# A change to a kernel

A Trainium2 kernel in raw Bass. Each change is traced through the code before it is run; then its result is given, and at the end why.

## The inputs

The reference program's inputs, by name, type and shape:

~~~text
x: float32 [2, 128, 256]
ctx_1024: float32 [2, 2048, 128]
mask_BxS2_bf1: bool [2, 2048]
L0_xattn_Wq: float32 [256, 2048]
L0_xattn_Wk: float32 [128, 1024]
L0_xattn_Wv: float32 [128, 1024]
L0_xattn_Wo: float32 [2048, 256]
L0_attn_w_qkv: float32 [256, 768]
L0_attn_w_out: float32 [256, 256]
L0_attn_q_gain: float32 [16]
L0_ffn_router_weight: float32 [8, 256]
L0_ffn_router_bias: float32 [8]
L0_ffn_gate_up_proj: float32 [8, 256, 512]
L0_ffn_gate_up_proj_bias: float32 [8, 512]
L0_ffn_down_proj: float32 [8, 256, 256]
L0_ffn_down_proj_bias: float32 [8, 256]
~~~

## The kernel

This version passes the check below. Parts that the changes do not touch are left out, as marked.

~~~python
import concourse.bass as bass
from concourse import mybir
from contextlib import ExitStack
import math
def perceiver_block(nc, x, ctx, mask, Wq, Wk, Wv, Wo, w_qkv, w_out, q_gain, router_w, router_b,
                    gate_up, gate_up_bias, down, down_bias, rope, out):
    f32, i32, f32r, bf16, u8 = mybir.dt.float32, mybir.dt.int32, mybir.dt.float32r, mybir.dt.bfloat16, mybir.dt.uint8
    ALU, ACT, AX = mybir.AluOpType, mybir.ActivationFunctionType, mybir.AxisListType
    P = 128
    B, T, D = x.shape
    KEYS, DV = ctx.shape[1], ctx.shape[2]
    DC = D // P
    H = Wq.shape[1] // P
    G = Wk.shape[1] // P
    KB = KEYS // P
    PAIRS = B * G
    SH = 16
    SD = D // SH
    E, TWO_I = gate_up.shape[0], gate_up.shape[2]
    IC = TWO_I // 2 // P
    SCALE = 1.0 / math.sqrt(P)
# ... lines 22 to 25 left out
    ALPHA, LIMIT = 1.702, 7.0
    es = ExitStack()
    with es:
# ... lines 29 to 31 left out
        def sb(name, shape, dt, over=None):
            n = size(dt)
            for s in shape[1:]:
                n *= s
            n = (n + 31) // 32 * 32
            if over is None:
                offset = at["next"]
                at["next"] += n
            else:
                offset = over["next"]
                over["next"] += n
                assert over["next"] <= over["end"], name
            return nc.alloc_sbuf_tensor_at(name, shape, dt, offset=offset)
# ... lines 45 to 58 left out
        gain_b = sb("gain_b", [P, SH], f32)
        rope_s = sb("rope_s", [P, 2, SD], f32)
        router_wT = sb("router_wT", [P, DC, E], f32)
        router_bb = sb("router_bb", [P, E], f32)
        gu_biasT = sb("gu_biasT", [P, IC, 2, E], f32)
# ... lines 64 to 98 left out
        qp = sb("qp", [P, PAIRS * 2 * P], f32, o)
# ... lines 100 to 104 left out
        wo_s = sb("wo_s", [P, H, D], f32, o)
        o = r_sm()
        wk_s = sb("wk_s", [P, G * P], f32, o)
        wv_s = sb("wv_s", [P, G * P], f32, o)
        wkT = sb("wkT", [P, G, P], f32, o)
        wvT = sb("wvT", [P, G, P], f32, o)
# ... lines 111 to 113 left out
        qT = sb("qT", [P, 2, 2 * B * T], f32, o)
        mask_u8 = sb("mask_u8", [P, B, KEYS], u8, o)
        h0 = sb("h0", [P, B, D], f32, o)
        hT0 = sb("hT0", [P, DC, B * T], f32, o)
        gu_bias = sb("gu_bias", [E, TWO_I], f32, o)
        router_s = sb("router_s", [E, D], f32, o)
        EA, DA = 3, 2
        o = r_late()
        gu_a = sb("gu_a", [P, EA, DC, TWO_I], f32, o)
        down_a = sb("down_a", [P, DA, IC, D], f32, o)
        o = r_p()
# ... lines 125 to 134 stand in the diff
        def per_row(name, shape, dt, piece, skip):
            out_ = []
            for b in range(B):
                o = r_ctx((2 * piece + b) * part + skip)
                out_.append(sb(f"{name}{b}", [P] + shape, dt, o))
                assert o["next"] <= r_ctx()["next"] + (2 * piece + b + 1) * part, name
            return out_
        qkz = per_row("qkz", [3, D], f32, 0, 0)
        qkT = per_row("qkT", [6, P], f32, 0, 3072)
        v1 = per_row("v1", [D], f32, 0, 6144)
        h1 = per_row("h1", [D], f32, 0, 7168)
        sq = per_row("sq", [2 * D], f32, 1, 0)
        res = per_row("res", [D], f32, 1, 0)
        hT1 = per_row("hT1", [DC * P], f32, 1, 2048)
        even = per_row("even", [2, SH // 2, SD], f32, 1, 3072)
        rot_a = per_row("rot_a", [2, SH // 2, SD], f32, 1, 4096)
        rot_b = per_row("rot_b", [2, SH // 2, SD], f32, 1, 5120)
        y1 = per_row("y1", [D], f32, 1, 6144)
        yT = per_row("yT", [DC * P], f32, 1, 7168)
        sm1 = per_row("sm1", [SH, P], f32, 2, 0)
        p1T = per_row("p1T", [2, 4, P], f32, 3, 0)
        x1 = per_row("x1", [D], f32, 3, 4096)
        x2 = per_row("x2", [D], f32, 3, 5120)
        hT2 = per_row("hT2", [DC, T], f32, 3, 6144)
        cmp_a = per_row("cmp_a", [E, E], f32, 3, 7168)
        cmp_b = per_row("cmp_b", [E, E], f32, 3, 7424)
        gatesT = per_row("gatesT", [P], f32, 3, 7680)
        norm_s = per_row("norm_s", [4, 2 * SH], f32, 0, 7168)
        stat_s = sb("stat_s", [P, B, 4, SH], f32)
        lg = per_row("lg", [E], f32, 1, 1024)
        top = per_row("top", [8], f32, 1, 1056)
        gap = per_row("gap", [4], f32, 1, 1088)
        rank = per_row("rank", [E], f32, 1, 1120)
        pick = per_row("pick", [2, E], f32, 1, 1152)
        gates = per_row("gates", [2, E], f32, 1, 1216)
        assert at["next"] <= nc.sbuf_usable_end, at
        ps = es.enter_context(nc.psum_tensor("ps", [P, 8 * 512], f32))
        def bank(k, n=512):
            return ps[:, 512 * k:512 * k + n]
        x_in, wk_in, ctx_in, mask_in = sem("x_in"), sem("wk_in"), [sem(f"ctx_in{b}") for b in range(B)], sem("mask_in")
        wq_in = [sem(f"wq_in{i}") for i in range(4)]
        wv_in, wo_in, small_in = sem("wv_in"), sem("wo_in"), sem("small_in")
# ... lines 177 to 184 left out
        scores_ready, scores_drained, nb_ready, exps = sem("scores_ready"), sem("scores_drained"), sem("nb_ready"), sem("exps")
        pT_ready, hi_ready, lo_ready = sem("pT_ready"), sem("hi_ready"), sem("lo_ready")
        u_ready, u_copied, proj_ready, proj_added = sem("u_ready"), sem("u_copied"), sem("proj_ready"), sem("proj_added")
# ... lines 188 to 206 left out
        def pair_loop(eng, body):
            body(0, 0)
            body(1, 1)
            with eng.Fori(1, G // 2) as two:
                body(two * 2, 2)
                body(two * 2 + 1, 3)
            for m in range(G, PAIRS + 2):
                body(m, m)
        def wait_above(eng, s, value, at_value):
            if at_value > 0:
                eng.wait_ge(s, value)
        def live(p):
            return 0 <= p < PAIRS
        def norm_count(n, b):
            return b if n == 0 else B + 2 * b + n - 1
        def norm_stats(dve, n, b, src):
# ... lines 223 to 227 left out
            dve.tensor_scalar(ln_ve[:, n, b:b + 1], ln_mv[:, n, b, 1:2], LN_EPS, None, ALU.add).then_inc(ln_var, 1)
        def norm_root(pool, n, b):
            k = norm_count(n, b)
            pool.wait_ge(ln_var, k + 1)
            pool.tensor_tensor(ln_rs[:, n, b:b + 1], ln_ve[:, n, b:b + 1], minus_half[:, 0:1], ALU.pow).then_inc(ln_rstd, 1)
        def norm_apply(dve, n, b, src, dst):
            k = norm_count(n, b)
# ... lines 235 to 270 stand in the diff
                pool.memset(qkz[b][:, :, :], 0.0).then_inc(s_("qkz_clear"), 1)
# ... lines 272 to 280 stand in the diff
                act.activation(dst, src, ACT.Copy).then_inc(s_(done), 1)
            if name == "hT1":
                copy_out("hT1_pe", hT1[b][:, :], bank(A_BANK, DC * P), "hT1_ready")
            elif name == "qk":
                act.wait_ge(s_("qk_pe"), b + 1)
                act.activation(sq[b][:, :], bank(B_BANK), ACT.Square).then_inc(s_("squares"), 1)
            elif name == "v":
                copy_out("v_pe", v1[b][:, :], bank(A_BANK, D), "v_ready")
            elif name == "qkTa":
                copy_out("qkTa_pe", qkT[b][:, 0:4, :], bank(A_BANK), "qkTa_ready")
            elif name == "qkTb":
                copy_out("qkTb_pe", qkT[b][:, 4:6, :], bank(B_BANK, 2 * P), "qkTb_ready")
            elif name[0] == "S":
                g = int(name[1])
                act.wait_ge(s_("self_nb"), 4 * b + g + 1)
                for n in range(4 * g, 4 * g + 4):
                    last = act.activation(sm1[b][:, n, :], sm1[b][:, n, :], ACT.Exp, bias=stat_s[:, b, 1, n:n + 1],
                                          accum_out=stat_s[:, b, 2, n:n + 1])
                last.then_inc(s_("self_exp"), 1)
            elif name in ("T0", "T2"):
# ... lines 301 to 304 left out
                act.activation(p1T[b][:, 0, :, :], bank(A_BANK), ACT.Copy).then_inc(s_("pT_act"), 1)
            elif name == "yT":
                copy_out("yT_pe", yT[b][:, :], bank(A_BANK, DC * P), "yT_ready")
            elif name == "hT2":
                copy_out("hT2_pe", hT2[b][:, :, :], bank(A_BANK, DC * P), "hT2_ready")
# ... lines 310 to 320 stand in the diff
            if b == B - 1:
                act.wait_ge(out_stored, 16 * B)
        def newton(dve, b, k):
            y, s, u = norm_s[b][:, 2, :], norm_s[b][:, 1, :], norm_s[b][:, 0, :]
            dve.wait_ge(s_("root_y"), 4 * b + k + 1)
            dve.scalar_tensor_tensor(out=u, in0=y, scalar=-0.5, in1=y, op0=ALU.mult, op1=ALU.mult).then_inc(s_("root_u"), 1)
            dve.wait_ge(s_("root_u"), 6 * b + 2 * k + 1)
            dve.tensor_tensor(u, u, s, ALU.mult).then_inc(s_("root_u"), 1)
            dve.wait_ge(s_("root_u"), 6 * b + 2 * k + 2)
            dve.scalar_tensor_tensor(out=y, in0=u, scalar=1.5, in1=y, op0=ALU.add, op1=ALU.mult).then_inc(s_("root_y"), 1)
        def dve_step(dve, name, b):
# ... lines 332 to 340 stand in the diff
                norm_apply(dve, 1, b, x1[b][:, :], h1[b][:, :])
            elif name == "qk":
                dve.wait_ge(s_("squares"), b + 1)
                dve.tensor_reduce(norm_s[b][:, 0, :], sq[b][:, :].rearrange("p (h d) -> p h d", d=SD), AX.X, ALU.add).then_inc(s_("norm_a"), 1)
                dve.wait_ge(s_("norm_a"), b + 1)
                dve.tensor_scalar(norm_s[b][:, 1, :], norm_s[b][:, 0, :], UNIT_EPS, None, ALU.add).then_inc(s_("norm_sums"), 1)
                dve.wait_ge(s_("norm_sums"), b + 1)
                dve.tensor_scalar(norm_s[b][:, 2, :].bitcast(i32), norm_s[b][:, 1, :].bitcast(i32), -0.5, ROOT_BITS,
                                  ALU.mult, ALU.add).then_inc(s_("root_y"), 1)
# ... lines 350 to 384 stand in the diff
                dve.wait_ge(s_("self_scores"), 4 * b + g + 1)
                for r in range(4):
                    n = 4 * g + r
                    last = dve.tensor_tensor_reduce(sm1[b][:, n, :], bank(A_BANK + g % 2)[:, r * P:(r + 1) * P], causal[:, :],
                                                    1.0, CAUSAL, ALU.add, ALU.max, stat_s[:, b, 0, n:n + 1])
                last.then_inc(s_("self_max"), 1)
                dve.wait_ge(s_("self_max"), 4 * b + g + 1)
                dve.tensor_scalar(stat_s[:, b, 1, 4 * g:4 * g + 4], stat_s[:, b, 0, 4 * g:4 * g + 4], -1.0, None, ALU.mult)\
                    .then_inc(s_("self_nb"), 1)
            elif name in ("T1", "T3"):
# ... lines 395 to 398 left out
                dve.tensor_copy(p1T[b][:, 1, :, :], bank(A_BANK).rearrange("p (h t) -> p h t", t=P)).then_inc(s_("pT_dve"), 1)
            elif name == "y":
# ... lines 401 to 404 left out
                y_v = bank(B_BANK, D).rearrange("p (c g r d) -> p c g r d", c=2, g=4, r=2)
                l_v = stat_s[:, b, 3, :].rearrange("p (g c r) -> p c g r", c=2, r=2)
                o_v = y1[b][:, :].rearrange("p (c g r d) -> p c g r d", c=2, g=4, r=2)
                for c in range(2):
                    for r in range(2):
                        last = dve.tensor_tensor(o_v[:, c, :, r, :], y_v[:, c, :, r, :],
                                                 l_v[:, c, :, r:r + 1].broadcast_to([P, 4, SD]), ALU.mult)
                last.then_inc(s_("y_ready"), 1)
# ... lines 413 to 418 stand in the diff
                norm_apply(dve, 2, b, x2[b][:, :], h1[b][:, :])
            elif name == "router":
                dve.wait_ge(s_("router_ready"), b + 1)
                dve.tensor_tensor(lg[b][:, :], bank(B_BANK, E), router_bb[:, :], ALU.add).then_inc(s_("lg"), 1)
                dve.wait_ge(s_("lg"), b + 1)
                dve.max(top[b][:, :], lg[b][:, :]).then_inc(s_("top"), 1)
                l_e = lg[b][:, :].unsqueeze(2).broadcast_to([P, E, E])
                l_j = lg[b][:, :].unsqueeze(1).broadcast_to([P, E, E])
                dve.tensor_tensor(cmp_a[b][:, :, :], l_j, l_e, ALU.is_gt)
                dve.tensor_tensor(cmp_b[b][:, :, :], l_j, l_e, ALU.is_equal).then_inc(s_("cmp"), 1)
                dve.wait_ge(s_("top"), b + 1)
                dve.tensor_tensor(gap[b][:, 0:1], top[b][:, 1:2], top[b][:, 0:1], ALU.subtract).then_inc(s_("gap"), 1)
            elif name == "rank":
                dve.wait_ge(s_("cmp"), b + 1)
                dve.tensor_tensor(cmp_b[b][:, :, :], cmp_b[b][:, :, :], lower[:, :, :], ALU.mult).then_inc(s_("before"), 1)
                dve.wait_ge(s_("before"), b + 1)
                dve.tensor_tensor(cmp_a[b][:, :, :], cmp_a[b][:, :, :], cmp_b[b][:, :, :], ALU.add).then_inc(s_("above"), 1)
                dve.wait_ge(s_("above"), b + 1)
                dve.tensor_reduce(rank[b][:, :], cmp_a[b][:, :, :], AX.X, ALU.add).then_inc(s_("ranked"), 1)
            elif name == "weigh":
                dve.wait_ge(s_("gap_exp"), b + 1)
                dve.tensor_scalar(gap[b][:, 2:3], gap[b][:, 1:2], 1.0, None, ALU.add).then_inc(s_("gap_one"), 1)
                dve.wait_ge(s_("ranked"), b + 1)
                dve.tensor_scalar(pick[b][:, 0, :], rank[b][:, :], 1.0, gap[b][:, 1:2], ALU.is_equal, ALU.mult).then_inc(s_("second"), 1)
                dve.wait_ge(s_("gap_one"), b + 1)
                dve.reciprocal(gap[b][:, 3:4], gap[b][:, 2:3]).then_inc(s_("gap_inv"), 1)
                dve.wait_ge(s_("second"), b + 1)
                dve.scalar_tensor_tensor(out=pick[b][:, 1, :], in0=rank[b][:, :], scalar=0.0, in1=pick[b][:, 0, :],
                                         op0=ALU.is_equal, op1=ALU.add).then_inc(s_("both"), 1)
                dve.wait_ge(s_("gap_inv"), b + 1)
                dve.wait_ge(s_("both"), b + 1)
                dve.tensor_scalar(gates[b][:, 0, :], pick[b][:, 1, :], gap[b][:, 3:4], None, ALU.mult)
                dve.tensor_scalar(gates[b][:, 1, :], pick[b][:, 1, :], gap[b][:, 3:4], 0.5, ALU.mult, ALU.mult).then_inc(s_("gates_ready"), 1)
            elif name == "gT":
                dve.wait_ge(s_("gatesT"), b + 1)
                dve.tensor_copy(gatesT[b][0:E, :], ps[0:E, 512 * A_BANK:512 * A_BANK + P]).then_inc(s_("gatesT_copied"), 1)
            elif name == "bias":
                dve.wait_ge(s_("bias_ready"), b + 1)
# ... lines 457 to 483 stand in the diff
                    if e == 0:
# ... lines 485 to 497 stand in the diff
            elif name == "qk":
                if b == 0:
                    pe.wait_ge(attn_w_in, 32)
                else:
                    pe.wait_ge(s_("res_init"), b)
                pe.wait_ge(s_("hT1_ready"), b + 1)
                for c in range(DC):
                    mm = pe.matmul(bank(B_BANK), hT1[b][:, c * P:(c + 1) * P], w_qkv_s[:, c, 0:2 * D], start=(c == 0), stop=(c == DC - 1))
                mm.then_inc(s_("qk_pe"), 1)
            elif name == "v":
                for c in range(DC):
                    mm = pe.matmul(bank(A_BANK, D), hT1[b][:, c * P:(c + 1) * P], w_qkv_s[:, c, 2 * D:3 * D], start=(c == 0), stop=(c == DC - 1))
                mm.then_inc(s_("v_pe"), 1)
            elif name in ("qkTa", "qkTb"):
                pe.wait_ge(s_("qk_final"), b + 1)
                if name == "qkTa":
                    pe.wait_ge(s_("v_ready"), b + 1)
                for n in range(4) if name == "qkTa" else range(4, 6):
                    dst = bank(A_BANK if n < 4 else B_BANK)[:, n % 4 * P:(n % 4 + 1) * P]
                    mm = pe.transpose(dst, qkz[b][:, n // DC, n % DC * P:(n % DC + 1) * P], ident[:, :])
                mm.then_inc(s_(name + "_pe"), 1)
            elif name[0] == "S":
                g = int(name[1])
                rows = slice(32 * g, 32 * g + 32)
                if g == 0:
                    pe.wait_ge(s_("qkTa_ready"), b + 1)
                    pe.wait_ge(s_("qkTb_ready"), b + 1)
# ... lines 525 to 531 left out
            elif name[0] == "T":
# ... lines 533 to 536 left out
                else:
                    pe.wait_ge(s_("pT_act") if g % 2 else s_("pT_dve"), 2 * b + (g - 1) // 2 + 1)
# ... lines 539 to 541 left out
            elif name[0] == "Y":
                g = int(name[1])
                pe.wait_ge(s_("pT_dve") if g % 2 else s_("pT_act"), 2 * b + g // 2 + 1)
# ... lines 545 to 551 left out
            elif name == "yT":
                pe.wait_ge(s_("y_ready"), b + 1)
                for c in range(DC):
                    mm = pe.transpose(bank(A_BANK)[:, c * P:(c + 1) * P], y1[b][:, c * P:(c + 1) * P], ident[:, :])
                mm.then_inc(s_("yT_pe"), 1)
            elif name == "proj":
                pe.wait_ge(s_("yT_ready"), b + 1)
                for c in range(DC):
                    mm = pe.matmul(bank(B_BANK, D), yT[b][:, c * P:(c + 1) * P], w_out_s[:, c, :], start=(c == 0), stop=(c == DC - 1))
                mm.then_inc(s_("self_proj"), 1)
            elif name == "hT2":
                pe.wait_ge(ln_out, norm_count(2, b) + 1)
                for c in range(DC):
                    mm = pe.transpose(bank(A_BANK)[:, c * P:(c + 1) * P], h1[b][:, c * P:(c + 1) * P], ident[:, :])
                mm.then_inc(s_("hT2_pe"), 1)
            elif name == "router":
                pe.wait_ge(s_("hT2_ready"), b + 1)
                for c in range(DC):
                    mm = pe.matmul(bank(B_BANK, E), hT2[b][:, c, :], router_wT[:, c, :], start=(c == 0), stop=(c == DC - 1))
                mm.then_inc(s_("router_ready"), 1)
            elif name == "gT":
                pe.wait_ge(s_("gates_ready"), b + 1)
                pe.transpose(ps[0:E, 512 * A_BANK:512 * A_BANK + P], gates[b][:, 0, :], ident[:, :]).then_inc(s_("gatesT"), 1)
            elif name == "bias":
                pe.wait_ge(s_("gatesT_copied"), b + 1)
                pe.matmul(bank(B_BANK, D), gatesT[b][0:E, :], down_b[:, :], start=True, stop=True).then_inc(s_("bias_ready"), 1)
            elif name == "expert":
                n = b
                if n < B * E:
                    row, e = n // E, n % E
                    if row == 0:
                        pe.wait_ge(gu_in[e], 16)
# ... lines 584 to 598 stand in the diff
                    o = n - 2
                    row, e = o // E, o % E
# ... lines 601 to 611 stand in the diff
        @block.sync
        def _(sp):
            sp.dma_start(xt[:, :, :], x.rearrange("b t d -> t b d")).then_inc(x_in, 16)
            sp.dma_start(wk_s[:, :], Wk).then_inc(wk_in, 16)
            ctx_v = ctx.rearrange("b (k p) d -> p b k d", p=P)
            for b in range(B):
# ... lines 618 to 638 left out
            sp.wait_ge(pT_ready, G * PAIRS)
# ... lines 640 to 645 left out
        def _(pool):
# ... lines 647 to 676 left out
            s, v = evacuated(("qp", G - 1))
            pool.wait_ge(s, v)
            split_q(0, 0, 0)
            split_q(1, 1, 1)
            with pool.Fori(1, G // 2) as two:
                split_q(two * 2, 0, 2)
                split_q(two * 2 + 1, 1, 3)
            for m in range(G, PAIRS):
# ... lines 685 to 693 stand in the diff
            for k, task in enumerate(prep):
                kind, n = task
                if k >= 8:
                    s, v = evacuated(prep[k - 8])
                    pe.wait_ge(s, v)
# ... lines 699 to 740 left out
                elif kind == "small":
                    pe.wait_ge(small_in, 16 * 6)
# ... lines 743 to 752 left out
            def body(m, a):
                par = a % 2
                for i in range(8):
                    if live(a):
# ... lines 757 to 759 left out
                        wait_above(pe, scores_drained, 8 * m + i - 1, 8 * a + i - 1)
                        dst = bank(i % 2)
# ... lines 762 to 781 left out
                    if live(a - d):
                        b = (a - d) // G
# ... lines 784 to 793 left out
                    if i == 6 and live(a - 2):
                        b = (a - 2) // G
                        pe.wait_ge(u_copied, m - 1)
                        for h in range(2):
                            w = wprime_v[:, bass.ds((m - 2 - G * b) * (2 * D) + h * D, D)]
                            mm = pe.matmul(bank(6 + a % 2)[:, h * D:(h + 1) * D], u_s[:, h * P:(h + 1) * P], w, start=True, stop=True)
                        mm.then_inc(proj_ready, 1)
# ... lines 801 to 807 stand in the diff
            act.dma_start(gu_bias[:, :], gate_up_bias).then_inc(small_in, 16)
            act.dma_start(router_s[:, :], router_w).then_inc(small_in, 16)
            act.dma_start(router_bb[:, :], router_b.partition_broadcast(P)).then_inc(small_in, 16)
            act.dma_start(gain_b[:, :], q_gain.partition_broadcast(P)).then_inc(small_in, 16)
            act.dma_start(rope_s[:, :, :], rope).then_inc(small_in, 16)
            act.dma_start(down_b[:, :], down_bias).then_inc(small_in, 16)
            for k, task in enumerate(prep):
# ... lines 815 to 817 left out
                if kind == "ctx":
                    if n % 4 == 0:
                        act.wait_ge(ctx_in[n // 4], 16)
                    act.activation(ctx_hi[:, 4 * n:4 * n + 4, :], ctx_s[:, 4 * n:4 * n + 4, :], ACT.Copy).then_inc(ctx_rounded, 1)
# ... lines 822 to 833 left out
                act.activation(o_, bk, ACT.Copy).then_inc(prep_act, 1)
            act.wait_ge(ctx_split, 8)
            def body(m, a):
                for i in range(8):
                    d = 1 if i >= 2 else 2
                    t = (i - 2) % 8
                    if live(a - d):
                        act.wait_ge(pT_ready, 8 * m + i - 9)
                        act.activation(pT_hi[:, t % 4, :], bank(4 + t % 2), ACT.Copy).then_inc(hi_ready, 1)
                    if i == 4 and live(a - 2):
                        act.wait_ge(u_ready, m - 1)
                        act.activation(u_s[:, :], bank(6 + a % 2, 2 * P), ACT.Copy).then_inc(u_copied, 1)
                    if i % 2 == 1:
                        d, h, half = (0, 0, (i - 5) // 2) if i >= 5 else (1, 1, (i - 1) // 2)
                        if live(a - d):
                            par, c = (a - d) % 2, 2 * h + half
                            act.wait_ge(nb_ready, 2 * (m - d) + h + 1)
                            act.activation(probs[:, par, h, half * 1024:(half + 1) * 1024],
                                           scores[:, h, half * 1024:(half + 1) * 1024], ACT.Exp,
                                           bias=neg_max[:, par, h:h + 1], scale=SCALE,
# ... lines 854 to 860 stand in the diff
            dve.memset(att_acc[:, :, :, :], 0.0).then_inc(acc_clear, 1)
            dve.wait_ge(x_in, 16)
            for b in range(B):
                norm_stats(dve, 0, b, xt[:, b, :])
            for b in range(B):
                norm_apply(dve, 0, b, xt[:, b, :], h0[:, b, :])
            for k, task in enumerate(prep):
# ... lines 868 to 871 left out
                if kind == "ctx":
# ... lines 873 to 877 left out
                    if n == 3:
                        dve.wait_ge(mask_in, 16)
                        dve.tensor_scalar(mask_bias[:, :, :], mask_u8[:, :, :], 1.0, MASKED, ALU.subtract, ALU.mult).then_inc(mask_ready, 1)
# ... lines 881 to 883 left out
                if kind == "small":
                    dve.tensor_copy(gu_biasT[:, :, :, :].rearrange("p a b c -> p (a b c)"), bk[:, 0:4 * E]).then_inc(acc_clear, 1)
# ... lines 886 to 891 left out
                elif kind == "qp":
                    for b in range(B):
                        last = dve.tensor_copy(qp[:, (b * G + n) * 2 * P:(b * G + n + 1) * 2 * P].rearrange("p (h t) -> p h t", h=2),
                                               bk.rearrange("p (h b t) -> p h b t", h=2, b=B)[:, :, b, :])
                    last.then_inc(prep_dve, 1)
# ... lines 897 to 903 left out
            def add_head(m, a, h):
                b, par = (a - 2) // G, a % 2
                if h == 0:
                    dve.wait_ge(proj_ready, m - 1)
                    wait_above(dve, proj_added, m - 2, a - 2)
                    dve.wait_ge(inv_ready, m - 1)
                last = dve.scalar_tensor_tensor(out=att_acc[:, b, h, :], in0=bank(6 + a % 2)[:, h * D:(h + 1) * D],
                                                scalar=head_inv[:, par, h:h + 1], in1=att_acc[:, b, h, :],
                                                op0=ALU.mult, op1=ALU.add)
                if h == 1:
                    last.then_inc(proj_added, 1)
            def body(m, a):
                for i in range(8):
# ... lines 917 to 920 left out
                    if live(a):
                        dve.wait_ge(scores_ready, 8 * m + i + 1)
                        wait_above(dve, exps, 4 * m + i // 2 - 3, 4 * a + i // 2 - 3)
                        wait_above(dve, scores_drained, 8 * m + i, 8 * a + i)
# ... lines 925 to 928 left out
                    if live(a):
                        b, h, par = a // G, i // 4, a % 2
                        keys = slice((i % 4) * 512, (i % 4 + 1) * 512)
                        dve.tensor_tensor_reduce(scores[:, h, keys], bank(i % 2), mask_bias[:, b, keys], 1.0,
                                                 row_max[:, par, i - 1:i] if i % 4 else -MASKED,
                                                 ALU.add, ALU.max, row_max[:, par, i:i + 1]).then_inc(scores_drained, 1)
                        if i % 4 == 3:
                            dve.wait_ge(scores_drained, 8 * m + i + 1)
                            dve.tensor_scalar(neg_max[:, par, h:h + 1], row_max[:, par, i:i + 1], -SCALE, None,
                                              ALU.mult).then_inc(nb_ready, 1)
                    if i == 6 and live(a - 1):
                        par = (a - 1) % 2
                        dve.wait_ge(exps, 4 * m)
                        dve.tensor_reduce(head_sum[:, par, :], row_sum[:, par, :].rearrange("p (h two) -> p h two", two=2),
                                          AX.X, ALU.add).then_inc(sums_ready, 1)
                        dve.wait_ge(sums_ready, m)
                        dve.reciprocal(head_inv[:, par, :], head_sum[:, par, :]).then_inc(inv_ready, 1)
                    if i == 7 and live(a - 2):
# ... lines 947 to 953 stand in the diff
_OUTS = [((2, 128, 256), 'float32')]
def _rope_table(tokens=128, width=16, base=10000.0):
    import numpy as _np
    half = width // 2
    freq = _np.float32(base) ** (-_np.arange(half, dtype=_np.float32) / _np.float32(half))
# ... lines 959 to 961 left out
def kernel(**inputs):
# ... lines 963 to 968 left out
    for name in _INS + ['rope']:
        a = _rope_table() if name == 'rope' else _np.ascontiguousarray(inputs[name])
# ... lines 971 to 981 left out
~~~

## The check

Each version is built for the chip and then run in the instruction-level simulator with its race detector on. The run must end, and the outputs must be finite and agree with the reference within bounds. A version can fail by a data race, a semaphore race, a deadlock, NaN or inf, wrong values, a read of memory that it has not written, or a refusal by the build. The simulator fills memory that was never written with NaN and refuses most reads of bytes that still belong to an earlier tile.

## Change 1, to the kernel above

~~~diff
--- before.py
+++ after.py
@@ -125,10 +125,11 @@
         gu_b = sb("gu_b", [P, E - EA, DC, TWO_I], f32, o)
         down_b_ = sb("down_b_", [P, E - DA, IC, D], f32, o)
         o = r_sm()
+        gate_r = sb("gate_r", [P, 2, IC * T], f32, o)
+        up_r = sb("up_r", [P, 2, IC * T], f32, o)
         gate_s = sb("gate_s", [P, 2, IC * T], f32, o)
+        up_c = sb("up_c", [P, 2, IC * T], f32, o)
         tanh_s = sb("tanh_s", [P, 2, IC * T], f32, o)
-        up_c = sb("up_c", [P, 2, IC * T], f32, o)
-        up_1 = sb("up_1", [P, 2, IC * T], f32, o)
         glu_s = sb("glu_s", [P, 2, IC * T], f32, o)
         act_s = sb("act_s", [P, 2, IC * T], f32, o)
         part = KB * P * 4
@@ -235,36 +236,69 @@
             dve.wait_ge(ln_rstd, k + 1)
             dve.tensor_scalar(dst, src, ln_mv[:, n, b, 0:1], ln_rs[:, n, b:b + 1], ALU.subtract, ALU.mult).then_inc(ln_out, 1)
         s_ = {name: sem(name) for name in (
-            "qkz_clear", "up_min", "up_ready", "qk_pe", "squares", "self_nb", "self_exp", "self_pT",
-            "self_y", "pT_act", "gap", "gap_exp", "gate_min", "tanh_ready", "res_added", "root_y", "root_u",
-            "att_sum", "x1_ready", "norm_a", "norm_sums", "norm_gain", "normed", "rotated", "qk_final",
-            "self_scores", "self_max", "pT_dve", "self_inv", "y_ready", "self_proj", "x2_ready",
-            "router_ready", "lg", "top", "cmp", "before", "above", "ranked", "gap_one", "second", "gap_inv",
-            "both", "gates_ready", "gatesT", "gatesT_copied", "bias_ready", "res_init", "gu_pe", "glu",
-            "down_ready", "act_ready", "hT1_pe", "hT1_ready", "v_pe", "v_ready", "qkTa_ready", "qkTb_ready",
-            "yT_pe", "yT_ready", "hT2_pe", "hT2_ready", "qkTa_pe", "qkTb_pe",)}.__getitem__
+            "root_y", "norm_gain", "qkz_clear", "normed", "rotated", "qk_final", "qk_pe", "squares",
+            "self_nb", "self_exp", "self_pT", "self_y", "pT_act", "gap", "gap_exp", "gate_min",
+            "tanh_ready", "gu_pe", "act_ready", "res_added", "root_u", "att_sum", "x1_ready", "norm_a",
+            "norm_sums", "self_scores", "self_max", "pT_dve", "self_inv", "y_ready", "self_proj",
+            "x2_ready", "router_ready", "lg", "top", "cmp", "before", "above", "ranked", "gap_one",
+            "second", "gap_inv", "both", "gates_ready", "gatesT", "gatesT_copied", "bias_ready", "res_init",
+            "glu", "down_ready", "gate_raw", "up_raw", "up_clip", "hT1_pe", "hT1_ready", "v_pe", "v_ready",
+            "qkTa_ready", "qkTb_ready", "yT_pe", "yT_ready", "hT2_pe", "hT2_ready", "qkTa_pe", "qkTb_pe",)}.__getitem__
         A_BANK, B_BANK = 2, 3
+        def down_bank(n):
+            return 6 + n % 2 if n else A_BANK
         def run_steps(eng, step, steps):
             for name, n in steps:
                 step(eng, name, n)
         SELF_0 = [
-            ("x1", "dve", 0), ("h1", "dve", 1), ("hT1", "pe", 2), ("hT1", "act", 3), ("qk", "pe", 4), ("qk", "act", 5),
-            ("v", "pe", 5), ("v", "act", 6), ("qk", "dve", 7), ("inv1", "dve", 8), ("inv2", "dve", 9), ("unit", "dve", 10),
-            ("rope", "dve", 11), ("qkTa", "pe", 12), ("qkTa", "act", 13), ("qkTb", "pe", 13), ("qkTb", "act", 14),
-            ("S0", "pe", 15), ("S0", "dve", 16), ("S0", "act", 17), ("S1", "pe", 17), ("S1", "dve", 18), ("S1", "act", 19),
-            ("S2", "pe", 19), ("S2", "dve", 20), ("S2", "act", 21), ("S3", "pe", 21), ("S3", "dve", 22), ("S3", "act", 23),
-            ("T0", "pe", 23), ("T0", "act", 24), ("T1", "pe", 25), ("Y0", "pe", 26), ("T1", "dve", 26), ("T2", "pe", 27),
-            ("Y1", "pe", 28), ("T2", "act", 28), ("T3", "pe", 29), ("Y2", "pe", 30), ("T3", "dve", 30), ("Y3", "pe", 31),
-            ("y", "dve", 32), ("yT", "pe", 33), ("yT", "act", 34), ("proj", "pe", 35), ("proj", "dve", 36), ("h2", "dve", 38),
-            ("hT2", "pe", 39), ("hT2", "act", 40), ("router", "pe", 41), ("router", "dve", 42), ("rank", "act", 43),
-            ("rank", "dve", 43), ("weigh", "dve", 44), ("gT", "pe", 45), ("gT", "dve", 46), ("bias", "pe", 47), ("bias", "dve", 48)]
+            ("x1", "dve", 0), ("x1b", "dve", 1), ("stats1", "dve", 2), ("h1", "dve", 4), ("hT1", "pe", 5), ("hT1", "act", 6),
+            ("qk", "pe", 7), ("qk", "act", 8), ("v", "pe", 8), ("v", "act", 9), ("qk", "dve", 10), ("inv1", "dve", 11),
+            ("inv2", "dve", 12), ("qkTa", "pe", 16), ("qkTa", "act", 17), ("qkTb", "pe", 17), ("qkTb", "act", 18),
+            ("S0", "pe", 19), ("S0", "dve", 20), ("S0", "act", 21), ("S1", "pe", 21), ("S1", "dve", 22), ("S1", "act", 23),
+            ("S2", "pe", 23), ("S2", "dve", 24), ("S2", "act", 25), ("S3", "pe", 25), ("S3", "dve", 26), ("S3", "act", 27),
+            ("T0", "pe", 27), ("T0", "act", 28), ("T1", "pe", 29), ("Y0", "pe", 29), ("T1", "dve", 30), ("T2", "pe", 31),
+            ("Y1", "pe", 31), ("T2", "act", 32), ("T3", "pe", 33), ("Y2", "pe", 33), ("T3", "dve", 34), ("Y3", "pe", 35),
+            ("y", "dve", 36), ("yT", "pe", 37), ("yT", "act", 38), ("proj", "pe", 39), ("proj", "dve", 40),
+            ("stats2", "dve", 41), ("h2", "dve", 43), ("hT2", "pe", 44), ("hT2", "act", 45), ("router", "pe", 46),
+            ("router", "dve", 47), ("rank", "act", 48), ("rank", "dve", 48), ("weigh", "dve", 49), ("gT", "pe", 50),
+            ("gT", "dve", 51), ("bias", "pe", 51), ("bias", "dve", 52)]
+        SELF_0 += [(n, eng, 53 + 3 * n + late) for n in range(3) for eng, late in (("pe", 0), ("act", 0), ("dve", 1))]
         def beside(eng, m, i):
-            return [(name, 0) for name, e, slot in SELF_0 if e == eng and m == G + 2 + slot // 8 and i == slot % 8] \
+            return [(name, 0) if isinstance(name, str) else ("expert", name)
+                    for name, e, slot in SELF_0 if e == eng and m == G + 2 + slot // 8 and i == slot % 8] \
                 if isinstance(m, int) else []
-        TAIL = [(name, 1) if isinstance(name, str) else ("expert", name) for name in (
-            "x1", "h1", 0, "hT1", "qk", 1, "v", "inv1", "inv2", "unit", "rope", 2, "qkTa", "qkTb", "S0", 3, "S1", "S2", "S3", 4,
-            "T0", "T1", "Y0", "T2", 5, "Y1", "T3", "Y2", "Y3", 6, "y", "yT", 7, "proj", "h2", "hT2", "router", 8, "rank",
-            "weigh", "gT", 9, "bias", 10, 11, 12, 13, 14, 15, 16, 17)]
+        def run_tail(eng, step, names):
+            run_steps(eng, step, [(name, 1) if isinstance(name, str) else ("expert", name) for name in names])
+        def rotate(eng, name, b):
+            if name == "unit":
+                eng.wait_ge(s_("root_y"), 4 * (b + 1))
+                eng.wait_ge(small_in, 16 * 6)
+                eng.tensor_tensor(norm_s[b][:, 3, 0:SH], norm_s[b][:, 2, 0:SH], gain_b[:, :], ALU.mult)
+                eng.tensor_copy(norm_s[b][:, 3, SH:2 * SH], norm_s[b][:, 2, SH:2 * SH]).then_inc(s_("norm_gain"), 1)
+                eng.wait_ge(s_("norm_gain"), b + 1)
+                eng.wait_ge(s_("qkz_clear"), b + 1)
+                qk_v = bank(B_BANK).rearrange("p (w n two d) -> p w n two d", w=2, two=2, d=SD)
+                rg_v = norm_s[b][:, 3, :].rearrange("p (w n two) -> p w n two", w=2, two=2)
+                for w in range(2):
+                    eng.tensor_tensor(even[b][:, w], qk_v[:, w, :, 0, :], rg_v[:, w, :, 0:1].broadcast_to([P, SH // 2, SD]), ALU.mult)
+                    dst = qkz[b][:, 1 + w, :].rearrange("p (n two d) -> p n two d", two=2, d=SD)
+                    last = eng.tensor_tensor(dst[:, :, 1, :], qk_v[:, w, :, 1, :], rg_v[:, w, :, 1:2].broadcast_to([P, SH // 2, SD]), ALU.mult)
+                last.then_inc(s_("normed"), 1)
+            elif name == "rope":
+                eng.wait_ge(s_("normed"), b + 1)
+                ev = even[b][:, :, :, :].rearrange("p w n d -> p (w n) d")
+                ra = rot_a[b][:, :, :, :].rearrange("p w n d -> p (w n) d")
+                rb = rot_b[b][:, :, :, :].rearrange("p w n d -> p (w n) d")
+                HD = SD // 2
+                eng.tensor_tensor(ra, ev, rope_s[:, 0:1, :].broadcast_to([P, SH, SD]), ALU.mult)
+                eng.tensor_tensor(rb[:, :, 0:HD], ev[:, :, HD:SD], rope_s[:, 1:2, 0:HD].broadcast_to([P, SH, HD]), ALU.mult)
+                eng.tensor_tensor(rb[:, :, HD:SD], ev[:, :, 0:HD], rope_s[:, 1:2, HD:SD].broadcast_to([P, SH, HD]), ALU.mult)\
+                    .then_inc(s_("rotated"), 1)
+                eng.wait_ge(s_("rotated"), b + 1)
+                for w in range(2):
+                    dst = qkz[b][:, 2 * w, :].rearrange("p (n two d) -> p n two d", two=2, d=SD)
+                    last = eng.tensor_tensor(dst[:, :, 0, :], rot_a[b][:, w], rot_b[b][:, w], ALU.add)
+                last.then_inc(s_("qk_final"), 1)
         def pool_step(pool, name, b):
             if name == "x1":
                 pool.wait_ge(proj_added, G * (b + 1))
@@ -272,9 +306,8 @@
                 norm_root(pool, 1, b)
             elif name == "proj":
                 norm_root(pool, 2, b)
-            elif name == "expert" and b < B * E:
-                pool.wait_ge(s_("up_min"), b + 1)
-                pool.tensor_scalar(up_1[:, b % 2, :], up_c[:, b % 2, :], -LIMIT, 1.0, ALU.max, ALU.add).then_inc(s_("up_ready"), 1)
+            elif name in ("unit", "rope"):
+                rotate(pool, name, b)
         def act_step(act, name, b):
             def copy_out(wait_for, dst, src, done):
                 act.wait_ge(s_(wait_for), b + 1)
@@ -310,11 +343,24 @@
             elif name == "rank":
                 act.wait_ge(s_("gap"), b + 1)
                 act.activation(gap[b][:, 1:2], gap[b][:, 0:1], ACT.Exp).then_inc(s_("gap_exp"), 1)
-            elif name == "expert" and b < B * E:
-                act.wait_ge(s_("gate_min"), b + 1)
-                act.activation(tanh_s[:, b % 2, :], gate_s[:, b % 2, :], ACT.Tanh, scale=ALPHA / 2).then_inc(s_("tanh_ready"), 1)
-            elif name == "expert" and b == B * E:
-                store(act, 0)
+            elif name == "expert":
+                n = b
+                if 1 <= n <= B * E:
+                    act.wait_ge(s_("gate_min"), n)
+                    act.activation(tanh_s[:, (n - 1) % 2, :], gate_s[:, (n - 1) % 2, :], ACT.Tanh, scale=ALPHA / 2)\
+                        .then_inc(s_("tanh_ready"), 1)
+                if n < B * E:
+                    k, e = n % 2, n % E
+                    act.wait_ge(s_("gu_pe"), n + 1)
+                    if n >= 2:
+                        act.wait_ge(s_("act_ready"), n - 1)
+                    for j, dst, done in ((0, gate_r, "gate_raw"), (1, up_r, "up_raw")):
+                        for ic in range(IC):
+                            last = act.activation(dst[:, k, ic * T:(ic + 1) * T], bank(k)[:, (j * IC + ic) * T:(j * IC + ic + 1) * T],
+                                                  ACT.Identity, bias=gu_biasT[:, ic, j, e:e + 1])
+                        last.then_inc(s_(done), 1)
+                if n == E + 4:
+                    store(act, 0)
         def store(act, b=B - 1):
             act.wait_ge(s_("res_added"), E * (b + 1))
             act.dma_start(out[b], res[b][:, :]).then_inc(out_stored, 16)
@@ -332,9 +378,11 @@
             if name == "x1":
                 dve.wait_ge(proj_added, G * (b + 1))
                 dve.tensor_tensor(y1[b][:, :], att_acc[:, b, 0, :], att_acc[:, b, 1, :], ALU.add).then_inc(s_("att_sum"), 1)
+            elif name == "x1b":
                 dve.wait_ge(s_("att_sum"), b + 1)
                 dve.scalar_tensor_tensor(out=x1[b][:, :], in0=y1[b][:, :], scalar=attend[:, b:b + 1], in1=xt[:, b, :],
                                          op0=ALU.mult, op1=ALU.add).then_inc(s_("x1_ready"), 1)
+            elif name == "stats1":
                 dve.wait_ge(s_("x1_ready"), b + 1)
                 norm_stats(dve, 1, b, x1[b][:, :])
             elif name == "h1":
@@ -350,35 +398,8 @@
                 newton(dve, b, 0)
             elif name in ("inv1", "inv2"):
                 newton(dve, b, int(name[3]))
-            elif name == "unit":
-                dve.wait_ge(s_("root_y"), 4 * (b + 1))
-                dve.wait_ge(small_in, 16 * 6)
-                dve.tensor_tensor(norm_s[b][:, 3, 0:SH], norm_s[b][:, 2, 0:SH], gain_b[:, :], ALU.mult)
-                dve.tensor_copy(norm_s[b][:, 3, SH:2 * SH], norm_s[b][:, 2, SH:2 * SH]).then_inc(s_("norm_gain"), 1)
-                dve.wait_ge(s_("norm_gain"), b + 1)
-                dve.wait_ge(s_("qkz_clear"), b + 1)
-                qk_v = bank(B_BANK).rearrange("p (w n two d) -> p w n two d", w=2, two=2, d=SD)
-                rg_v = norm_s[b][:, 3, :].rearrange("p (w n two) -> p w n two", w=2, two=2)
-                for w in range(2):
-                    dve.tensor_tensor(even[b][:, w], qk_v[:, w, :, 0, :], rg_v[:, w, :, 0:1].broadcast_to([P, SH // 2, SD]), ALU.mult)
-                    dst = qkz[b][:, 1 + w, :].rearrange("p (n two d) -> p n two d", two=2, d=SD)
-                    last = dve.tensor_tensor(dst[:, :, 1, :], qk_v[:, w, :, 1, :], rg_v[:, w, :, 1:2].broadcast_to([P, SH // 2, SD]), ALU.mult)
-                last.then_inc(s_("normed"), 1)
-            elif name == "rope":
-                dve.wait_ge(s_("normed"), b + 1)
-                ev = even[b][:, :, :, :].rearrange("p w n d -> p (w n) d")
-                ra = rot_a[b][:, :, :, :].rearrange("p w n d -> p (w n) d")
-                rb = rot_b[b][:, :, :, :].rearrange("p w n d -> p (w n) d")
-                HD = SD // 2
-                dve.tensor_tensor(ra, ev, rope_s[:, 0:1, :].broadcast_to([P, SH, SD]), ALU.mult)
-                dve.tensor_tensor(rb[:, :, 0:HD], ev[:, :, HD:SD], rope_s[:, 1:2, 0:HD].broadcast_to([P, SH, HD]), ALU.mult)
-                dve.tensor_tensor(rb[:, :, HD:SD], ev[:, :, 0:HD], rope_s[:, 1:2, HD:SD].broadcast_to([P, SH, HD]), ALU.mult)\
-                    .then_inc(s_("rotated"), 1)
-                dve.wait_ge(s_("rotated"), b + 1)
-                for w in range(2):
-                    dst = qkz[b][:, 2 * w, :].rearrange("p (n two d) -> p n two d", two=2, d=SD)
-                    last = dve.tensor_tensor(dst[:, :, 0, :], rot_a[b][:, w], rot_b[b][:, w], ALU.add)
-                last.then_inc(s_("qk_final"), 1)
+            elif name in ("unit", "rope"):
+                rotate(dve, name, b)
             elif name[0] == "S":
                 g = int(name[1])
                 dve.wait_ge(consts_ready, 2)
@@ -413,6 +434,7 @@
             elif name == "proj":
                 dve.wait_ge(s_("self_proj"), b + 1)
                 dve.tensor_tensor(x2[b][:, :], x1[b][:, :], bank(B_BANK, D), ALU.add).then_inc(s_("x2_ready"), 1)
+            elif name == "stats2":
                 dve.wait_ge(s_("x2_ready"), b + 1)
                 norm_stats(dve, 2, b, x2[b][:, :])
             elif name == "h2":
@@ -457,27 +479,22 @@
                 dve.tensor_tensor(res[b][:, :], bank(B_BANK, D), x2[b][:, :], ALU.add).then_inc(s_("res_init"), 1)
             elif name == "expert":
                 n = b
-                if n < B * E:
-                    k, e = n % 2, n % E
-                    dve.wait_ge(s_("gu_pe"), n + 1)
-                    for ic in range(IC):
-                        last = dve.tensor_scalar(gate_s[:, k, ic * T:(ic + 1) * T], bank(4 + k)[:, ic * T:(ic + 1) * T],
-                                                 gu_biasT[:, ic, 0, e:e + 1], LIMIT, ALU.add, ALU.min)
-                    last.then_inc(s_("gate_min"), 1)
-                    for ic in range(IC):
-                        last = dve.tensor_scalar(up_c[:, k, ic * T:(ic + 1) * T], bank(4 + k)[:, (IC + ic) * T:(IC + ic + 1) * T],
-                                                 gu_biasT[:, ic, 1, e:e + 1], LIMIT, ALU.add, ALU.min)
-                    last.then_inc(s_("up_min"), 1)
                 if 1 <= n <= B * E:
                     k = (n - 1) % 2
                     dve.wait_ge(s_("tanh_ready"), n)
                     dve.scalar_tensor_tensor(out=glu_s[:, k, :], in0=tanh_s[:, k, :], scalar=1.0, in1=gate_s[:, k, :],
                                              op0=ALU.add, op1=ALU.mult).then_inc(s_("glu"), 1)
                     dve.wait_ge(s_("glu"), n)
-                    dve.wait_ge(s_("up_ready"), n)
                     if n >= 3:
                         dve.wait_ge(s_("down_ready"), n - 2)
-                    dve.tensor_tensor(act_s[:, k, :], glu_s[:, k, :], up_1[:, k, :], ALU.mult).then_inc(s_("act_ready"), 1)
+                    dve.scalar_tensor_tensor(out=act_s[:, k, :], in0=up_c[:, k, :], scalar=1.0, in1=glu_s[:, k, :],
+                                             op0=ALU.add, op1=ALU.mult).then_inc(s_("act_ready"), 1)
+                if n < B * E:
+                    k = n % 2
+                    dve.wait_ge(s_("gate_raw"), n + 1)
+                    dve.tensor_scalar(gate_s[:, k, :], gate_r[:, k, :], LIMIT, None, ALU.min).then_inc(s_("gate_min"), 1)
+                    dve.wait_ge(s_("up_raw"), n + 1)
+                    dve.tensor_scalar(up_c[:, k, :], up_r[:, k, :], LIMIT, -LIMIT, ALU.min, ALU.max).then_inc(s_("up_clip"), 1)
                 if 2 <= n:
                     row, e = (n - 2) // E, (n - 2) % E
                     dve.wait_ge(s_("down_ready"), n - 1)
@@ -485,13 +502,14 @@
                         dve.wait_ge(s_("res_init"), row + 1)
                     else:
                         dve.wait_ge(s_("res_added"), n - 2)
-                    dve.scalar_tensor_tensor(out=res[row][:, :], in0=bank(6 + n % 2, D), scalar=gates[row][:, 1, e:e + 1],
+                    dve.scalar_tensor_tensor(out=res[row][:, :], in0=bank(down_bank(n - 2), D), scalar=gates[row][:, 1, e:e + 1],
                                              in1=res[row][:, :], op0=ALU.mult, op1=ALU.add).then_inc(s_("res_added"), 1)
         def pe_step(pe, name, b):
             if name == "hT1":
                 pe.wait_ge(ln_out, norm_count(1, b) + 1)
                 if b > 0:
                     pe.wait_ge(s_("gatesT_copied"), b)
+                    pe.wait_ge(s_("res_added"), 1)
                 for c in range(DC):
                     mm = pe.transpose(bank(A_BANK)[:, c * P:(c + 1) * P], h1[b][:, c * P:(c + 1) * P], ident[:, :])
                 mm.then_inc(s_("hT1_pe"), 1)
@@ -584,15 +602,15 @@
                     if e == 0:
                         pe.wait_ge(s_("hT2_ready"), row + 1)
                     if n == 0:
-                        pe.wait_ge(proj_added, PAIRS)
+                        pe.wait_ge(scores_drained, 8 * PAIRS)
                     if n >= 2:
-                        pe.wait_ge(s_("up_min"), n - 1)
+                        pe.wait_ge(s_("up_raw"), n - 1)
                     w = gu_a[:, e] if e < EA else gu_b[:, e - EA]
                     for j in range(2):
                         for ic in range(IC):
                             for c in range(DC):
                                 lhs = w[:, c, ic * 2 * P:(ic + 1) * 2 * P].rearrange("p (i two) -> p two i", two=2)[:, j, :]
-                                mm = pe.matmul(bank(4 + n % 2)[:, (j * IC + ic) * T:(j * IC + ic + 1) * T], lhs, hT2[row][:, c, :],
+                                mm = pe.matmul(bank(n % 2)[:, (j * IC + ic) * T:(j * IC + ic + 1) * T], lhs, hT2[row][:, c, :],
                                                start=(c == 0), stop=(c == DC - 1))
                     mm.then_inc(s_("gu_pe"), 1)
                 if n >= 2:
@@ -601,11 +619,13 @@
                     if row == 0:
                         pe.wait_ge(down_in[e], 16)
                     pe.wait_ge(s_("act_ready"), o + 1)
+                    if o == 1:
+                        pe.wait_ge(proj_added, PAIRS)
                     if o >= 2:
                         pe.wait_ge(s_("res_added"), o - 1)
                     w = down_a[:, e] if e < DA else down_b_[:, e - DA]
                     for ic in range(IC):
-                        mm = pe.matmul(bank(6 + o % 2, D), act_s[:, o % 2, ic * T:(ic + 1) * T], w[:, ic, :],
+                        mm = pe.matmul(bank(down_bank(o), D), act_s[:, o % 2, ic * T:(ic + 1) * T], w[:, ic, :],
                                        start=(ic == 0), stop=(ic == IC - 1))
                     mm.then_inc(s_("down_ready"), 1)
         block = es.enter_context(nc.Block())
@@ -685,9 +705,9 @@
                 split_q(m, m % 2, m)
                 if m == G + 3:
                     run_steps(pool, pool_step, [("x1", 0)])
-                if m == G + 6:
+                if m == G + 7:
                     run_steps(pool, pool_step, [("proj", 0)])
-            run_steps(pool, pool_step, TAIL)
+            run_tail(pool, pool_step, ("x1", "proj"))
         @block.tensor
         def _(pe):
             pe.wait_ge(ident_ready, 1)
@@ -801,7 +821,9 @@
                     run_steps(pe, pe_step, beside('pe', m, i))
             wprime_v = wprime[:, :, :].rearrange("p h n -> p (h n)")
             pair_loop(pe, body)
-            run_steps(pe, pe_step, TAIL)
+            run_tail(pe, pe_step, (3, "hT1", "qk", "v", 4, "qkTa", "qkTb", "S0", "S1", 5, "S2", "S3", 6, "T0", "T1", "Y0",
+                                  "T2", "Y1", "T3", "Y2", "Y3", "yT", "proj", 7, "hT2", "router", 8, 9, "gT", "bias",
+                                  10, 11, 12, 13, 14, 15, 16, 17))
         @block.scalar
         def _(act):
             act.dma_start(mask_u8[:, :, :].rearrange("p b n -> p (b n)"), mask.rearrange("b n -> (b n)").partition_broadcast(P)).then_inc(mask_in, 16)
@@ -854,7 +876,8 @@
                                            accum_out=row_sum[:, par, c:c + 1]).then_inc(exps, 1)
                     run_steps(act, act_step, beside('act', m, i))
             pair_loop(act, body)
-            run_steps(act, act_step, TAIL)
+            run_tail(act, act_step, ("hT1", 3, "qk", "v", 4, "qkTa", "qkTb", "S0", 5, "S1", "S2", 6, "S3", "T0", "T2", "yT",
+                                    7, "hT2", 8, "rank", 9, 10, 11, 12, 13, 14, 15, 16, 17))
             store(act)
         @block.vector
         def _(dve):
@@ -947,7 +970,9 @@
                         add_head(m, a, 1)
                     run_steps(dve, dve_step, beside('dve', m, i))
             pair_loop(dve, body)
-            run_steps(dve, dve_step, TAIL)
+            run_tail(dve, dve_step, ("x1", "x1b", "stats1", "h1", 3, "qk", "inv1", "inv2", "unit", "rope", 4, "S0", "S1", 5,
+                                    "S2", "S3", 6, "T1", "T3", "y", "proj", "stats2", "h2", 7, "router", 8, "rank",
+                                    "weigh", 9, "gT", "bias", 10, 11, 12, 13, 14, 15, 16, 17))
 _INS = ['x', 'ctx_1024', 'mask_BxS2_bf1', 'L0_xattn_Wq', 'L0_xattn_Wk', 'L0_xattn_Wv', 'L0_xattn_Wo', 'L0_attn_w_qkv',
         'L0_attn_w_out', 'L0_attn_q_gain', 'L0_ffn_router_weight', 'L0_ffn_router_bias', 'L0_ffn_gate_up_proj',
         'L0_ffn_gate_up_proj_bias', 'L0_ffn_down_proj', 'L0_ffn_down_proj_bias']
~~~

### Trace

1. The diff in order.
   - r_sm tiles: `gate_r` and `up_r` are added, `up_1` goes, and the rest are reordered.
   - Semaphores: `gate_raw`, `up_raw`, `up_clip` are added; `up_min` and `up_ready` go.
   - `down_bank(n)`: bank 2 for n = 0, else bank 6 or 7.
   - SELF_0: new slots, steps split into `x1b`, `stats1`, `stats2`, and experts 0 to 2 appended.
   - TAIL becomes a `run_tail` list per engine; `rotate` is a shared helper.
   - pool_step: the expert branch is replaced by `unit`/`rope`.
   - act_step: bias add from PSUM, tanh one step later, and the store at n == E + 4.
   - dve_step: `x1` and `proj` are split, `unit`/`rope` go through `rotate`, and the expert clips from SBUF.
   - pe_step: an extra wait in `hT1`; experts write banks 0 and 1; down goes to `down_bank`.
   - Pool block: `proj` moves to G + 7, and the tail is `("x1", "proj")`.
   - PE, ACT and DVE tails: new orders.

2. Space in r_sm. `bk[:, 0:4 * E]` filling `gu_biasT` gives 2·IC = 4, so IC = 2. With T = 128 each tile is 2·256·4 = 2048 B, and seven take 14336 B. The earlier tenants of the same region include four tiles of G·512 B. The printed pair loop and `Y0` to `Y3` slots imply G of at least 4, and the 1024 columns of `L0_xattn_Wk` make it 8, hence 16384 B. That already exceeds 14336 B, and `sb` accepted those tenants within `over["end"]`. Growth is one 2048 B tile, so it fits.

3. New operands. ScalarE reads `bank(k)` with `ACT.Identity, bias=gu_biasT[:, ic, j, e:e + 1]`, a [P,1] pointer operand, into SBUF; the Trainium skill on PSUM lets ScalarE read fp32 there. The DVE clips now read SBUF tiles. `gate_r` is written by ACT before `gate_raw` reaches n + 1, and DVE waits for n + 1. `up_r` is covered likewise by `up_raw`. Neither is read unwritten.

4. The tiles of slot k = n % 2. ACT at n >= 2 waits `act_ready >= n - 1`, the finish of expert n - 2. That DVE op follows the clips of n - 2 in issue order, and ACT already needed `gate_min` at n - 1 for the tanh. `up_clip` is never waited on by the product, but the product of n is issued one expert step later and after a wait on `glu`, whose op stands between. This part holds on the printed lines, apart from any strictness of the race detector about same-engine ordering.

5. The split steps for row 0. `x1` (slot 0), `x1b` (1), `stats1` (2), `h1` (4) are all "dve" entries; `att_sum`, `x1_ready` and `ln_var` keep their producers and waits. Pool's `("x1", 0)` at m = G + 3 runs the clear of `qkz` and `norm_root(pool, 1, 0)`, which waits `ln_var >= 3`; the norm 1 statistics of row 0 make the third increment. This closes.

6. `unit` and `rope` for row 0. Old SELF_0 had `("unit", "dve", 10), ("rope", "dve", 11)`. In the new list the sequence is `("inv1", "dve", 11)`, `("inv2", "dve", 12), ("qkTa", "pe", 16)`. Slots 13 to 15 hold nothing. The only addition is `SELF_0 += [...]`, whose names are the integers 0, 1, 2 for pe, act and dve. Does another engine run them for row 0?

7. All callers of `rotate`. They are `pool_step` and `dve_step`, each under `name in ("unit", "rope")`. DVE gets names from `beside('dve', m, i)`, which has neither, and from its tail, which has `"unit", "rope"` but through `run_tail`, which pairs every string with 1. Pool gets `[("x1", 0)]` at m = G + 3, `[("proj", 0)]` at m = G + 7, and the tail `("x1", "proj")`. Pool never calls `beside`. Thus nothing in the printed calls runs `rotate(..., 0)`. Unprinted spans are not altered by the diff, and the earlier code kept both row 0 steps in SELF_0, so a copy of them there would have run them twice.

8. Which counts are missing. `rotate` is the sole printed place that increments `norm_gain`, `normed`, `rotated` and `qk_final`. PE's step at slot 16 is m = G + 4, i = 0: `pe.wait_ge(s_("qk_final"), b + 1)`, that is 1. At that moment the count is 0.

9. Could the tail's row 1 rotation meet that wait? It stands in DVE's queue after `pair_loop(dve, body)`. Inside that loop at slot 20 (m = G + 4, i = 4) DVE runs `S0` of row 0, with `dve.wait_ge(s_("self_scores"), 4 * b + g + 1)`, value 1. The score matmuls come from PE's `S0` at slot 19, behind `qkTa` in PE's stream and themselves waiting on `qkTa_ready`. PE is blocked at slot 16, so DVE cannot pass slot 20, and the row 1 rotation is never reached. The wait closes on itself: PE needs `qk_final` 1, the only possible incrementer sits behind DVE's wait for PE.

10. Reached at all? For PAIRS = 2G, m = G + 4 is run by `for m in range(G, PAIRS + 2)`, since G + 4 < 2G + 2 for G >= 4. ACT at slot 17 waits `qkTa_pe >= 1` and stalls too. Even were the loop shorter, the row 0 steps would then be missing altogether.

11. Had Pool been given the row 0 steps, `rotate` reads `bank(B_BANK)`, and the Trainium skill on PSUM says GpSimd cannot access PSUM. As written `pool_step` never takes that branch, so no such instruction is emitted and the build has nothing to refuse there.

12. Remaining places. Row 0 experts sit at slots 53 and later, behind the block. Experts on banks 0 and 1 wait `scores_drained >= 8 * PAIRS`. Down 0 on bank 2 follows `gatesT_copied` indirectly through `bias`, and row 1's `hT1` adds `res_added >= 1`. None is met before step 8's wait.

13. Weighing. The missing row 0 rotation stops PE on every schedule, before any new expert code executes. No earlier printed access is left unordered. The forecast is a hang: PE waiting for `qk_final`, DVE for `self_scores`, ACT for `qkTa_pe`.

Verdict before the run: it deadlocks (chance of passing: 4 in 100).

### Result

The version deadlocked.

~~~text
DeadlockException: Deadlock detected!
simulate(): machine quiescent with 18 timeline(s) still parked — deadlock:
  core 0 I-1540: parked on SemWait { wait: SyncWait { sync_type: semaphore, id: 165, ant_name: Some("qk_final"), wait_mode: sem_ge_imm, wait_value: Some(1), wait_reg: None }, receive_overhead_ns: 12 }
  core 0 I-191: parked on SemWait { wait: SyncWait { sync_type: semaphore, id: 151, ant_name: Some("pT_ready"), wait_mode: sem_ge_imm, wait_value: Some(128), wait_reg: None }, receive_overhead_ns: 0 }
  core 0 I-2896: parked on SemWait { wait: SyncWait { sync_type: semaphore, id: 151, ant_name: Some("pT_ready"), wait_mode: sem_ge_imm, wait_value: Some(88), wait_reg: None }, receive_overhead_ns: 8 }
[cut]
~~~

## Trying a fix

Steps 6 to 9 found this: I-1540, parked on `qk_final` at 1, is PE's row 0 `qkTa`. The two `pT_ready` waits, 128 and 88, are consequences; the message is cut there. Row 0's `unit` and `rope` belong on DVE, since `rotate` reads PSUM, in the empty slots 13 and 14.

~~~diff
--- before.py
+++ after.py
@@ -254,5 +254,6 @@
             ("x1", "dve", 0), ("x1b", "dve", 1), ("stats1", "dve", 2), ("h1", "dve", 4), ("hT1", "pe", 5), ("hT1", "act", 6),
             ("qk", "pe", 7), ("qk", "act", 8), ("v", "pe", 8), ("v", "act", 9), ("qk", "dve", 10), ("inv1", "dve", 11),
-            ("inv2", "dve", 12), ("qkTa", "pe", 16), ("qkTa", "act", 17), ("qkTb", "pe", 17), ("qkTb", "act", 18),
+            ("inv2", "dve", 12), ("unit", "dve", 13), ("rope", "dve", 14),
+            ("qkTa", "pe", 16), ("qkTa", "act", 17), ("qkTb", "pe", 17), ("qkTb", "act", 18),
             ("S0", "pe", 19), ("S0", "dve", 20), ("S0", "act", 21), ("S1", "pe", 21), ("S1", "dve", 22), ("S1", "act", 23),
             ("S2", "pe", 23), ("S2", "dve", 24), ("S2", "act", 25), ("S3", "pe", 25), ("S3", "dve", 26), ("S3", "act", 27),
~~~

DVE runs `rotate` for row 0 after `inv2`, when `root_y` reaches 4, and raises `qk_final` to 1 before its own wait in `S0`. Row 1 then reaches 2, as its waits ask. No space or new semaphore is needed. The remaining risk is a fault hidden behind the hang: early experts on banks 0 to 2, the weights' arrival in left-out lines, and the interleaved tails. Their printed waits appear to close, so a pass is likely. Chance of passing: 85 in 100.

The patched version passed the check.

The run confirms the cause and the forecast: with `unit` and `rope` on DVE for row 0, the check passes, which the simulator alone shows, as the patched version was not run on a chip. This cures the hang with no wait beyond those in `rotate`. The try's ground for DVE holds for `unit` alone: only that branch reads `bank(B_BANK)`, which Pool cannot access, while `rope` reads SBUF tiles, so PSUM does not bar it from Pool. The `unit`/`rope` branch of `pool_step` remains uncalled.

## Why change 1 failed

A wait whose sole possible increment stands behind the waiter cannot end; this follows from the code. Before the change, `SELF_0` gave DVE `("unit", "dve", 10), ("rope", "dve", 11)` between `inv2` and PE's `qkTa`, so the increment was issued for row 0 without PE having to pass its wait. A chip would hang as well (not run).

The trace in hindsight. The forecast of a hang was right. Steps 6 to 9 decided it.

Step 10 is false: "ACT at slot 17 waits `qkTa_pe >= 1`". At m = 12, i = 1 ACT first waits `pT_ready` for 8 * 12 + 1 - 9 = 88, and the message shows 88 unmet.

Step 13 repeats it, and its "DVE for `self_scores`" is likely false: at i = 1 DVE needs `scores_ready` 98, before slot 20; the PE increment is left out.

Step 2 has a wrong ground: "`Y0` to `Y3` slots imply G of at least 4", since those index the SH = 16 heads; the message's 128 = G * PAIRS with PAIRS = 2G gives G = 8. Its space verdict stands: with G = 8 the four tiles `wk_s`, `wv_s`, `wkT` and `wvT` alone take 16384 B of that region.

The deadlocked run stops before the orderings of step 12 are reached. The patched version goes through them and those of step 4, and the check finds no fault there.

To carry over. When a schedule table is rewritten and steps move between engines, list each step per row and check that every awaited semaphore still gets enough issued increments that do not themselves stand behind the wait, not only a helper that contains them.
